# A change to a kernel

A Trainium2 kernel in Tile. Each change is traced through the code before it is run; then its result is given, and at the end why.

## The inputs

From the reference program:

~~~python
kernel_name = 'mk_prb_d2_jaxref_r4_de5c35'
~~~

The reference program's inputs, by name, type and shape:

~~~text
L0_attn_x: float32 [8, 512, 256]
L0_attn_Wq: float32 [256, 1024]
L0_attn_Wk: float32 [256, 1024]
L0_attn_Wv: float32 [256, 1024]
L0_attn_Wproj: float32 [1024, 256]
L0_attn_q_rms_w: float32 [64]
L0_attn_k_rms_w: float32 [64]
L0_attn_omega: float32 [16]
L0_attn_u: float32 [16, 64]
L0_ffn_gate_w: float32 [32, 256]
L0_ffn_gate_b: float32 [32]
L0_ffn_w1: float32 [32, 257, 1024]
L0_ffn_w2: float32 [32, 1025, 256]
L1_attn_W_K: float32 [256, 256]
L1_attn_W_V: float32 [256, 256]
L1_attn_W1: float32 [64, 256]
L1_attn_W2: float32 [256, 64]
L1_attn_m1: float32 [64, 256]
L1_attn_m2: float32 [256, 64]
L1_ffn_router_w: float32 [16, 256]
L1_ffn_router_b: float32 [16]
L1_ffn_w1: float32 [1024, 256]
L1_ffn_b1: float32 [1024]
L1_ffn_w2: float32 [256, 1024]
L1_ffn_b2: float32 [256]
~~~

## The kernel

This version passes the check below. Parts that the changes do not touch are left out, as marked.

~~~python
from contextlib import ExitStack
import concourse.bass as bass
import concourse.tile as tile
from concourse import mybir
from concourse._compat import with_exitstack
from concourse.masks import make_identity
F32 = mybir.dt.float32
BF16 = mybir.dt.bfloat16
AF = mybir.ActivationFunctionType
ALU = mybir.AluOpType
AX = mybir.AxisListType
PSUM = bass.MemoryType.PSUM
# ... lines 13 to 15 left out
NC = C // P
# ... lines 17 to 23 left out
NSP = 3
NSER = 7
E, FH, BPG = 32, 1024, 4
# ... lines 27 to 31 left out
NFC = OUTF // P
# ... lines 33 to 37 left out
    pass
class Op:
    __slots__ = ("eng", "cost", "fn", "deps", "prio", "acq", "rel", "mode", "end", "left", "users",
                 "got", "readers", "last")
class Plan:
    LAT = {"PE": 220, "DVE": 140, "ACT": 140, "POOL": 90, "DMA": 0}
    SWITCH = 96
    SECOND = 57, 104
    def __init__(self, **slots):
        self.ops = []
        self.slots = {k: [(0.0, i) for i in range(n)] for k, n in slots.items()}
        self.tiles = {}
        self.pairs = [[0.0, 0.0] for _ in range(4)]
    def op(self, eng, cost, fn, deps, prio, acq=(), rel=(), mode="F", lat=0):
        o = Op()
        o.eng, o.cost, o.fn, o.prio, o.acq, o.rel, o.mode = eng, cost, fn, prio, acq, rel, mode
        o.deps = list(deps)
        o.end = lat
        self.ops.append(o)
        return o
    def tile(self, r, k=0):
        return self.tiles[r][self.now.got[r][k]]
    def when(self, r):
        if r == "w":
            return sorted((max(p), k) for k, p in enumerate(self.pairs) if None not in p)
        if r == "b":
            return sorted((t, 2 * k + h) for k, p in enumerate(self.pairs)
                          for h, t in enumerate(p) if t is not None)
        return self.slots[r]
    def take(self, r, at):
        if r == "w":
            k = self.when(r)[0][1]
            self.pairs[k] = [None, None]
            return k
        if r == "b":
            def other(k):
                return self.pairs[k // 2][1 - k % 2]
            k = min(self.when(r), key=lambda x: (x[0] > at, other(x[1]) is not None, -(other(x[1]) or 0), x[0]))[1]
            self.pairs[k // 2][k % 2] = None
            return k
        return self.slots[r].pop(0)[1]
    def give(self, r, k, at):
        if r == "w":
            self.pairs[k] = [at, at]
        elif r == "b":
            self.pairs[k // 2][k % 2] = at
        else:
            self.slots[r].append((at, k))
            self.slots[r].sort()
    def emit(self):
        for o in self.ops:
            o.users = []
        for o in self.ops:
            o.left = len(o.deps)
            for d in o.deps:
                d.users.append(o)
        order = sorted(self.ops, key=lambda o: o.prio)
        free = dict.fromkeys(self.LAT, 0.0)
        mode = "F"
        ready = {e: [o for o in order if o.eng == e and not o.left] for e in free}
# ... lines 98 to 103 stand in the diff
            horizon = order[low].prio + self.AHEAD
            best = None
            for e, ops in ready.items():
                pick = None
# ... lines 108 to 114 stand in the diff
                    need = {}
                    for r in o.acq:
                        need[r] = need.get(r, 0) + 1
                    ok = True
                    for r, n in need.items():
                        s = self.when(r)
                        if len(s) < n:
                            ok = False
                            break
                        start = max(start, s[n - 1][0])
                    if ok and e != "PE" and (pick is None or start < pick[0] - 1e-6):
                        pick = (start, o)
                        if start <= free[e]:
                            break
                    if ok and e == "PE":
                        able.append((start, o))
                if able:
                    pick = self.choose(able, free[e], mode)
                if pick and (best is None or pick[0] < best[0]):
                    best = pick
            start, o = best
            cost = o.cost
            if o.eng == "PE":
                if o.mode != mode:
                    cost += self.SWITCH
                    if o.mode == "F":
                        cost += self.SECOND[cost > 700]
                mode = o.mode
            free[o.eng] = start + cost
            o.end += start + cost + self.LAT[o.eng]
            o.got, o.readers, o.last = {}, 0, 0
            for r in o.acq:
                o.got.setdefault(r, []).append(self.take(r, start))
            for r in o.rel:
                k, end = 0, o.end
                if not isinstance(r, str):
                    by, r, k, *n = r
                    by.readers = (by.readers or (n or [1])[0]) - 1
                    by.last = end = max(by.last, end)
                    if by.readers:
                        continue
                    k = by.got[r][k]
                self.give(r, k, end)
            self.now = o
            ready[o.eng].remove(o)
            done.add(id(o))
            left -= 1
            o.fn()
            for x in o.users:
                x.left -= 1
# ... lines 165 to 175 stand in the diff
        can = [o for s, o in able if s <= now + 1e-6]
        alone = mode == "F" and sum(o.mode == "R" for o in can) < 2
        def due(o):
            if o.mode == mode:
                return o.prio - self.SAME
            if "F" not in (o.mode, mode):
                return o.prio - self.OTHER
            return o.prio + self.ALONE * (alone and o.mode == "R")
        best = min(can, key=due)
        return now, best
@with_exitstack
def tile_two_layer_block(
    ctx: ExitStack,
    tc: tile.TileContext,
    x: bass.AP,
    wq: bass.AP,
    wk: bass.AP,
    wv: bass.AP,
    wproj: bass.AP,
    q_rms_w: bass.AP,
    k_rms_w: bass.AP,
    omega: bass.AP,
    u: bass.AP,
    gate_w: bass.AP,
    gate_b: bass.AP,
    ew1: bass.AP,
    ew2: bass.AP,
    a_wk: bass.AP,
    a_w1: bass.AP,
    a_w2: bass.AP,
    router_w: bass.AP,
    router_b: bass.AP,
    f_w1: bass.AP,
    f_b1: bass.AP,
    f_w2: bass.AP,
    f_b2: bass.AP,
    out: bass.AP,
):
    nc = tc.nc
    ctx.enter_context(nc.allow_non_contiguous_dma(reason="small vectors"))
    const = ctx.enter_context(tc.tile_pool(name="const", bufs=1))
    res = ctx.enter_context(tc.tile_pool(name="res", bufs=B))
    ewp = ctx.enter_context(tc.tile_pool(name="ew", bufs=5))
    psum = ctx.enter_context(tc.tile_pool(name="psum", bufs=1, space=PSUM))
    banks = {
        "w": [[psum.tile([P, 512], F32, tag=f"w{k}{h}", name=f"w{k}{h}") for h in range(2)]
              for k in range(4)],
    }
    ident = const.tile([P, P], F32, tag="ident", name="ident")
    make_identity(nc, ident)
    ident16 = const.tile([P, P], BF16, tag="ident16", name="ident16")
    make_identity(nc, ident16)
    later = const.tile([P, T], BF16, tag="later", name="later")
    bst = const.tile([P, NPR, T], BF16, tag="bst", name="bst")
    nhalf = const.tile([P, 8], F32, tag="nhalf", name="nhalf")
    nc.gpsimd.memset(nhalf, -0.5)
    cj = const.tile([P, NT], F32, tag="cj", name="cj")
    nc.gpsimd.iota(cj, pattern=[[-P, NT]], base=MID, channel_multiplier=-1,
                   allow_small_or_imprecise_dtypes=True)
    def rsqrt(pool, src, n, tag):
# ... lines 236 to 249 left out
    with tc.tile_pool(name="pb", bufs=2) as pb, tc.tile_pool(name="pb1", bufs=1) as pb1:
        NU = NPR * NT
# ... lines 252 to 259 left out
        plan.tiles = banks
# ... lines 261 to 265 left out
        def turn_halves(dst, src, one=None, back=False):
# ... lines 267 to 278 left out
        after = mybir.DependencyInfo(mybir.DependencyClass.Sync, mybir.DependencyReason.DATA)
        def cross(dst, lhs, rhs, n, cost, deps, w, acq, rel=()):
            m = Grp()
            def go(part):
                if part == 0:
                    m.outs = dst()
                    m.last = []
                for k in range(n):
                    for i in range(2):
# ... lines 288 to 292 left out
                        if part == 0 and k == n - 1:
                            m.last.append(x.ins.name)
                        if part == 1 and k == 0:
                            tc.add_manual_dep(x.ins, m.seen, after, reason="row halves change")
            a = op("PE", cost, lambda: go(0), deps, w, acq=["w", *acq], mode="R")
            def see():
                x = nc.vector.memset(seen, 0.0)
                m.seen = x.ins.name
                for other in m.last:
                    tc.add_manual_dep(x.ins, other, after, reason="row halves change")
            f = op("DVE", 72, see, [a], w)
            return a, op("PE", cost, lambda: go(1), [f], w, rel=rel, mode="R")
# ... lines 305 to 316 left out
        def row_scales():
# ... lines 318 to 320 left out
            for h in range(2):
                k = slice(h * D, (h + 1) * D)
                for j in range(2):
                    first = NSP * j
                    nc.gpsimd.affine_select(
                        out=rows[k, j, :], in_=rows[k, j, :], compare_op=ALU.is_ge, fill=0.0,
                        base=-first, pattern=[[-2 * NSP, NPR]], channel_multiplier=1,
                    )
                    nc.gpsimd.affine_select(
                        out=rows[k, j, :], in_=rows[k, j, :], compare_op=ALU.is_ge, fill=0.0,
                        base=first + NSP - 1, pattern=[[2 * NSP, NPR]], channel_multiplier=-1,
# ... lines 332 to 346 left out
        op("PE", 4260, warm, (), -30.0, acq=["b"], rel=["b"])
# ... lines 348 to 352 left out
        def load(dst, src, prio, cost=470, acq=(), by="DMA"):
            go = nc.scalar if by == "ACT" else nc.sync
            return op(by, 100 if by == "ACT" else cost, lambda: go.dma_start(dst, src), (), prio,
# ... lines 356 to 373 left out
        v_w = [op("DVE", 70, lambda: nc.vector.tensor_scalar(
            w128[:, 0:1], w128[:, 0:1], D**-0.5, None, ALU.mult), v_w, -9.0)]
# ... lines 376 to 382 left out
        def log1p_steps(z, y, y2, p):
            v = nc.vector
            out = [
                lambda: v.tensor_scalar(y(), z(), 2.0, None, ALU.add),
# ... lines 387 to 391 left out
            for k in range(NSER - 1, -1, -1):
                out.append(lambda k=k: v.scalar_tensor_tensor(
                    p(), p(), 2.0 / (2 * k + 1), (y2 if k else y)(), ALU.add, ALU.mult))
            return out
        oz, oy, oy2 = (om[:, k, :] for k in (1, 2, 3))
        deps = [op("DVE", 86, lambda: nc.vector.scalar_tensor_tensor(
            oz, om[:, 0, :], -1.0, om[:, 0, :], ALU.mult, ALU.min), [v_om], -6.9)]
# ... lines 399 to 401 left out
        deps = [op("DVE", 86, lambda: nc.vector.scalar_tensor_tensor(
            om_sb, om[:, 0, :], 0.0, om_sb, ALU.max, ALU.add), deps, -6.5)]
        v_om = [op("DVE", 86, lambda: nc.vector.tensor_mul(om_sb, om_sb, slope), deps + [v_sl], -6.4,
                   rel=["pr0"])]
# ... lines 406 to 422 left out
        def gate_weights(g, at, behind):
# ... lines 424 to 437 left out
            s = [op("DVE", 334, lambda: nc.vector.tensor_reduce(
                m.un, m.sq[:, :HG], AX.X, ALU.add), [*d, *behind], at + 0.01)]
            d = [op("DVE", 334, lambda: nc.vector.tensor_mul(
                mine, mine, kwb.unsqueeze(1).to_broadcast([P, HG, D])), d, at + 0.015)]
            r = [op("POOL", 1030, lambda: nc.gpsimd.tensor_tensor(m.un, m.un, phalf, ALU.pow),
                    s, at + 0.02)]
            r = [op("DVE", 86, lambda: nc.vector.tensor_scalar(m.un, m.un, U_EPS, None, ALU.max),
                    r, at + 0.03)]
            r = [op("DVE", 86, lambda: nc.vector.reciprocal(m.un, m.un), r, at + 0.04)]
            d = [op("DVE", 598, products, d + s + w_qk[g][:1], at + 0.07)]
            d = [op("DVE", 598, lambda: nc.vector.tensor_reduce(
                m.gw.rearrange("p k h -> p (k h)"), m.sq, AX.X, ALU.add), d, at + 0.08)]
            w_g[g] = [op("DVE", 86, lambda: nc.vector.tensor_mul(
                wvg_sb[:, :, g, GW:], m.gw, m.un.unsqueeze(1).to_broadcast([P, NC, HG])),
                d + r, at + 0.09, rel=["sq"] + (["eh", "gT"] if g == NHG - 1 else []))]
        x_in = {}
        x_T = {}
        def norm_rows(b, at, parts):
# ... lines 456 to 470 left out
            for k, ts in enumerate(parts):
                a_ = at + 0.3 * k
                t0, t1 = ts[0], ts[-1] + 1
                first = -26.0 + k if k < 2 else -23.35
                ld = op("DMA", 470 * len(ts), lambda ts=ts: fetch(ts), (),
                        a_ - 8 if b else first, lat=2000,
# ... lines 477 to 483 left out
                ve = op("DVE", 86, lambda t0=t0, t1=t1: nc.vector.tensor_scalar(
                    m.ve[:, t0:t1], m.mv[:, t0:t1, 1], EPS, None, ALU.add), ag, a_ + 0.02)
# ... lines 486 to 490 left out
                    nb = op("DVE", 86, lambda t0=t0, t1=t1: nc.vector.scalar_tensor_tensor(
                        m.ve[:, t0:t1], m.mv[:, t0:t1, 0], -1.0, m.rs[:, t0:t1],
                        ALU.mult, ALU.mult), [rs], a_ + 0.04)
                for t in ts:
# ... lines 495 to 499 left out
                        xn = op("DVE", 334, lambda t=t: nc.vector.tensor_scalar(
                            m.x[:, t, :], m.x[:, t, :], m.mv[:, t, 0:1], m.rs[:, t : t + 1],
                            ALU.subtract, ALU.mult), [rs], a_ + 0.1)
                    pt = {}
                    def turn(t=t, pt=pt):
                        pt[0] = w_tile()
                        turn_halves(pt[0], m.x[:, t, :])
# ... lines 507 to 512 left out
                    tn = op("PE", 218, turn, [xn], a_ + 0.2, acq=["w"], mode="R")
# ... lines 514 to 531 left out
        tg = op("PE", 150, turn_gw, [v_g, begun], 4.0, acq=["b"], mode="G")
        v_g = op("DVE", 130, lambda: nc.vector.tensor_copy(
            gwT, early.pg[:, : NC * E].rearrange("p (c e) -> p c e", c=NC)), [tg], 4.1, rel=[(tg, "b", 0), "xr"])
# ... lines 535 to 545 left out
        tb = op("PE", 600, turn_eb, [ld], 20.0, acq=["b"], rel=["eh"], mode="G")
        v_eb = op("DVE", 334, lambda: nc.vector.tensor_copy(
            eb1T, early.pe[:, : FH // P * E].rearrange("p (k e) -> p k e", e=E)), [tb], 20.1,
            rel=[(tb, "b", 0)])
        merged = []
        def choose(half, at):
            m = Grp()
            bs = range(half * BPG, (half + 1) * BPG)
            def wide(name):
                return pb.tile([P, T], F32, tag="yT", name=f"{name}_{half}", bufs=NPR * NHG + 3)
            def logits():
                m.lg = b_tile()
                for dc in range(NC):
                    for i, b in enumerate(bs):
# ... lines 560 to 575 left out
            def turn():
                m.pt = b_tile()
                for t in range(NT):
                    nc.tensor.transpose(
                        m.pt[:, t * P : (t + 1) * P], psel[:, half, t * P : (t + 1) * P], ident
                    )
# ... lines 582 to 584 left out
            def merge():
                m.pm = b_tile()
                for t in range(NT):
                    for i, b in enumerate(bs):
# ... lines 589 to 607 left out
            xt = [o for b in bs for two in x_T[b] for o in two]
            d = [op("PE", 1716, logits, xt + [v_g], at, acq=["b"], mode="E")]
            d = [op("ACT", 575, biased, d + v_b, at + 0.1, acq=["yT"], rel=[(d[0], "b", 0)])]
            d = [op("DVE", 598, lambda: nc.vector.tensor_reduce(
                m.nm, m.logit, AX.X, ALU.max, negate=True), d, at + 0.2)]
# ... lines 613 to 618 left out
            d = [op("DVE", 598, lambda: nc.vector.tensor_sub(psel[:, half, :], m.prob, m.rest), d,
                    at + 0.8, rel=["yT"] * 3)]
            d = [op("PE", 436, turn, d, at + 1.0, acq=["b"])]
            d = [op("DVE", 598, out, d, at + 1.1, acq=["yT"], rel=[(d[0], "b", 0)])]
            d = [op("PE", 1720, merge, d, at + 1.3, acq=["b"], rel=["yT"] + ["ew"] * BPG, mode="E")]
            d = [op("DVE", 334, m_out, d, at + 1.4, acq=["xr"], rel=[(d[0], "b", 0)])]
            d = [op("PE", 218, m_turn, d, at + 1.5, acq=["b"], rel=["xr"])]
# ... lines 626 to 640 left out
        def produce(n):
# ... lines 642 to 645 left out
            def project_one(t, w):
# ... lines 647 to 661 left out
                a = op("PE", 1716, q_k, [*x_T[b][t], *w_qk[g]], at + w, acq=["b", "tm"])
                projected.append(a)
                v = op("PE", 876, val, [*x_T[b][t], *w_v[g], *w_g[g]], at + w + 0.01,
# ... lines 665 to 667 left out
            def project_two(t0, w):
# ... lines 669 to 676 left out
                def q_k():
                    two = bank(s.pq)
                    return two
                def val():
                    two = bank(s.pv)
                    return [x[:, : GW + HG] for x in two]
                a0, a = cross(q_k, x_of, lambda k, rows: wqk_sb[rows, k, g, :], NC, 1716,
                              [*x_T[b][t0], *x_T[b][t0 + 1]] + w_qk[g] + vals[-1:], at + w, ["tm"] * 2)
                projected.append(a)
                v0, v = cross(val, x_of, lambda k, rows: wvg_sb[rows, k, g, :], NC, 876,
                              [*x_T[b][t0], *x_T[b][t0 + 1]] + w_v[g] + w_g[g], at + w + 0.01, ["v"] * 2)
                vals.append(v)
                for t in ts:
                    project(t, w + T_W[t - t0], a0, a, v0, v, t > t0)
            def project(t, w, a0, a, v0, v, last, psum="w"):
                cols = slice(t * P, (t + 1) * P)
                def qk_out():
                    s.tm[t] = pb.tile([P, 2 * HG, D], F32, tag="tm", name=f"tm_{n}_{t}")
                    nc.scalar.copy(s.tm[t], s.pq[t].rearrange("p (h d) -> p h d", d=D))
                def square():
                    s.sq[t] = pb.tile([P, 2 * HG, D], F32, tag="sq", name=f"sq_{n}_{t}", bufs=1)
                    nc.scalar.activation(s.sq[t], s.tm[t], AF.Square)
                def v_out():
                    s.v[t] = pb.tile([P, GW], F32, tag="v", name=f"v_{n}_{t}", bufs=2 * NT + 1)
                    nc.scalar.copy(s.v[t], s.pv[t][:, :GW])
                def g_out():
                    if t == 0:
                        s.gl = pb.tile([P, NT * HG], F32, tag="gl", name=f"gl_{n}")
                    nc.vector.tensor_copy(
                        s.gl[:, t * HG : (t + 1) * HG], s.pv[t][:, GW : GW + HG]
                    )
                def total():
                    s.ss[t] = pb.tile([P, 2 * HG], F32, tag="ss", name=f"ss_{n}_{t}")
                    nc.vector.tensor_reduce(s.ss[t], s.sq[t], AX.X, ALU.add)
                def mean():
                    nc.vector.tensor_scalar(s.ss[t], s.ss[t], 1.0 / D, EPS, ALU.mult, ALU.add)
                def root():
                    s.rs[t] = rsqrt(pb, s.ss[t], 2 * HG, "rsqk")
                def scale():
                    nc.vector.tensor_mul(
                        s.tm[t], s.tm[t],
                        s.rs[t].unsqueeze(2).to_broadcast([P, 2 * HG, D]),
                    )
                def g_scale():
                    gl = s.gl[:, t * HG : (t + 1) * HG]
                    nc.vector.tensor_mul(gl, gl, s.rs[t][:, HG:])
                def turn():
                    if t == 0:
                        s.qT = pb.tile([P, NPR, T], F32, tag="qT", name=f"qT_{n}")
                        s.kT = pb.tile([P, NPR, T], F32, tag="kT", name=f"kT_{n}")
                    flat = s.tm[t].rearrange("p h d -> p (h d)")
                    s.pt[t] = w_tile()
                    turn_halves(s.pt[t], flat)
                def q_out(h):
                    nc.scalar.activation(
                        s.qT[:, :, t * P + h * D : t * P + (h + 1) * D],
                        blocks(s.pt[t][h], 2 * NPR)[:, :NPR, :], AF.Copy, scale=w128[:, 0:1],
                    )
                def k_out(h):
                    nc.vector.tensor_scalar(
# ... lines 737 to 750 stand in the diff
                tm = op("DVE", 598, scale, [rt], at + w + 0.3)
                gs = op("DVE", 73, g_scale, [rt, go], at + w + 0.31, rel=["rs"])
                first = ["qk"] if t == 0 else []
                tn = op("PE", 436, turn, [tm], at + w + 1.3, acq=["w"] + first, rel=["tm"],
                        mode="R")
                give = [(tn, "w", 0, 2)]
                q0 = op("ACT", 256, lambda: q_out(0), [tn] + v_w, at + w + 1.4)
                k1 = op("DVE", 201, lambda: k_out(1), [tn] + v_w, at + w + 1.4)
                q1 = op("ACT", 256, lambda: q_out(1), [q0, k1], at + w + 1.4, rel=give)
                k0 = op("DVE", 201, lambda: k_out(0), [q0, k1], at + w + 1.4, rel=give)
                s.vo.append(vo)
                s.ready += [q1, k0]
                s.gs.append(gs)
            def gate(w):
                sh = [P, NT * HG]
                def least():
                    s.gz = pb.tile(sh, F32, tag="gz", name=f"gz_{n}")
                    nc.vector.scalar_tensor_tensor(s.gz, s.gl, -1.0, s.gl, ALU.mult, ALU.min)
                def relu():
                    nc.vector.tensor_scalar(s.gl, s.gl, D**-0.5, 0.0, ALU.mult, ALU.max)
                last = op("DVE", 86, least, s.gs, at + w)
                ex = op("ACT", 174, lambda: nc.scalar.activation(
                    s.gz, s.gz, AF.Exp, scale=D**-0.5), [last], at + w + 0.1)
                re = op("DVE", 86, relu, [last], at + w + 0.1)
                def slopes():
                    s.xg = pb.tile([P, 2, NT, HG], F32, tag="xg", name=f"xg_{n}")
                    nc.vector.tensor_mul(
                        s.xg[:, 0], s.gl.rearrange("p (t h) -> p t h", h=HG),
                        om_sb[:, g * HG : (g + 1) * HG].unsqueeze(1).to_broadcast([P, NT, HG]),
                    )
                def series():
                    s.gy, s.gy2, s.gp = (
                        pb.tile(sh, F32, tag=k, name=f"{k}_{n}") for k in ("gy", "gy2", "gp")
                    )
                steps = log1p_steps(lambda: s.gz, lambda: s.gy, lambda: s.gy2, lambda: s.gp)
                first = steps[0]
                steps[0] = lambda: (series(), first())
                steps += [lambda: nc.vector.tensor_add(s.gl, s.gl, s.gp), slopes]
                deps = [ex, re] + v_om
                for i, f in enumerate(steps):
                    deps = [op("DVE", 86, f, deps, at + w + 0.2 + 0.01 * i,
                               rel=["gl"] if f is slopes else [])]
                def offsets():
                    nc.gpsimd.tensor_tensor(
                        s.xg[:, 1], s.xg[:, 0], cj.unsqueeze(2).to_broadcast([P, NT, HG]),
                        ALU.mult,
                    )
                    s.left = s.xg.rearrange("p a t h -> p a (t h)")
                def part(c):
                    for q in range(NPR):
                        rows = gtm.rearrange("p t h d -> p d t h")
                        r0 = 2 * NSP * q + c
                        nc.gpsimd.tensor_copy(
                            rows[:, r0 : r0 + NSP + 1 : NSP],
                            s.left.rearrange("p a (t q h) -> p q a t h", q=NPR, h=2)[:, q],
                        )
                def rest(c):
                    nxt = pb.tile([P, 2, NT * HG], F32, tag=f"xr{c}", name=f"xr{c}_{n}", bufs=1)
                    for q in range(NPR):
                        rows = gtm.rearrange("p t h d -> p d t h")
# ... lines 811 to 823 left out
                def turn():
                    s.gpt = w_tile()
                    turn_halves(s.gpt, gtm.rearrange("p t h d -> p (t h d)"), ident16)
# ... lines 827 to 834 left out
                tn = op("PE", 220, turn, deps, at + w + 1.2, acq=["w"], rel=["gtm"], mode="R")
# ... lines 836 to 838 left out
                s.ready += [o0, o1]
            s.vo, s.ready, s.gs = [], [], []
# ... lines 841 to 848 left out
        def attend(u):
# ... lines 850 to 871 left out
            def most(h):
# ... lines 873 to 875 left out
                nc.vector.tensor_tensor_reduce(
                    m.p[:, h, :], m.sc[h][:, :w], later[:, T - w :], -1.0, BIG,
                    ALU.add, ALU.min, m.nm[:, h : h + 1],
# ... lines 879 to 881 left out
                    m.sums = pb.tile([P, 2], F32, tag="sums", name=f"sums_{u}", bufs=3)
# ... lines 883 to 893 left out
            def turn():
                if c == 0:
                    pp.tri = pb.tile([P, 2, 2, NTRI, D], F32, tag="prT", name=f"prT_{pr}")
                m.pt = w_tile()
                for h in range(2):
                    turn_halves([x[:, h * (i + 1) * D :] for x in m.pt], m.p[:, h, :], back=True)
# ... lines 900 to 902 left out
                if half:
                    nc.scalar.copy(dst, src)
                else:
                    nc.vector.tensor_copy(dst, src)
            last = ["qk", "gT"] if u % NU == NU - 1 else []
            sc = op("PE", 270 * (i + 1), scores, s.ready + consts, u, acq=["w", "hold"], rel=last, mode="R")
            m0 = op("DVE", 130 + 1.034 * w, lambda: most(0), [sc], u + 0.1, acq=["nm", f"pr{i}"])
            m1 = op("DVE", 130 + 1.034 * w, lambda: most(1), [sc, m0], u + 0.11,
                    rel=[(sc, "w", 0), "hold"])
            e0 = op("ACT", 254 + 0.83 * w, lambda: expo(0), [m0], u + 0.2, acq=["sums"])
            e1 = op("ACT", 254 + 0.83 * w, lambda: expo(1), [m1, e0], u + 0.21, rel=["nm"])
            rc = op("DVE", 71, recip, [e0, e1], u + 0.4, acq=["rinv"], rel=["sums"])
            d0 = op("POOL", 238 + 0.85 * w, lambda: divide(0), [rc], u + 0.5)
            d1 = op("POOL", 238 + 0.85 * w, lambda: divide(1), [rc], u + 0.51, rel=["rinv"])
            first = ["prT"] if c == 0 else []
            tn = op("PE", 219 * (i + 1), turn, [d0, d1], u + 1.9, acq=["w"] + first,
                    rel=[f"pr{i}"], mode="R")
            o0 = op("DVE", 69 + 1.034 * w, lambda: out(0), [tn], u + 1.95, rel=[(tn, "w", 0, 2)])
            o1 = op("ACT", 57 + 0.83 * w, lambda: out(1), [tn], u + 1.95, rel=[(tn, "w", 0, 2)])
            pp.copies += [o0, o1]
            if c == NT - 1:
                def values():
                    pp.yp = b_tile()
                    for j in range(NT):
                        for h in range(2):
                            hh = 2 * q + h
                            nc.tensor.matmul(
                                pp.yp[h * D : (h + 1) * D, j * P :],
                                s.v[j][:, hh * D : (hh + 1) * D],
                                pp.tri[:, :, h, j : j + 4 * (NT - 1 - j) + 1 : 4, :].rearrange(
                                    "p a i f -> p i a f"),
                                start=(j == 0), stop=(j == NT - 1),
                            )
                def y_out():
                    yT[pr] = pb.tile([P, T], F32, tag="yT", name=f"yT_{pr}", bufs=NPR * NHG + 3)
                    nc.scalar.copy(yT[pr], pp.yp)
                done = ["prT"] + (["v"] * NT if q == NPR - 1 else [])
                y = op("PE", 2144, values, pp.copies + s.vo, u + 2.5, acq=["b"], rel=done,
                       mode="C")
                pp.yo = op("ACT", 485, y_out, [y], u + 2.6, acq=["yT"], rel=[(y, "b", 0)])
        xl = {}
        def output(b, tp, w):
            nk = H * D // P
            o = Grp()
            ts = range(2 * tp, 2 * tp + 2)
            def load():
                x1.append(res.tile([P, NT, C], F32, tag="res", name=f"x1_{b}"))
                nc.sync.dma_start(x1[b], x[b].rearrange("(t p) c -> p t c", p=P))
            def project():
                o.po = w_tile()
                return [x[:, :C] for x in o.po]
            def add(i):
                t = ts[i]
                nc.vector.tensor_add(x1[b][:, t, :], o.po[i][:, :C], x1[b][:, t, :])
            if tp == 0:
                xl[b] = op("DMA", 2600, load, vals[2 * NHG * b : 2 * NHG * (b + 1)], w - 2, lat=2000)
            p0, po = cross(project,
                           lambda i, k, rows: yT[b * nk + k][rows, ts[i] * P : (ts[i] + 1) * P],
                           lambda k, rows: wp_sb[rows, k, :], nk, 3450,
                           [pair[b * nk + k].yo for k in range(nk)] + [w_p], w, [],
# ... lines 963 to 969 stand in the diff
            g, part = divmod(m, 4)
            def bias():
                ebias[g] = pb.tile([P, C], F32, tag="b2g", name=f"b2g_{g}", bufs=1)
                for q in range(EPG):
                    nc.sync.dma_start(
                        ebias[g][32 * q : 32 * (q + 1), :],
                        ew2[g * EPG + q, FH, :].partition_broadcast(32),
                    )
            def weights(q):
                e = g * EPG + q
                wt = ewp.tile([P, 1024], F32, tag="ew", name=f"ew_{m}_{q}")
                half = part % 2
                if part < 2:
                    nc.sync.dma_start(
                        wt.rearrange("p (c f) -> p c f", c=NC),
                        ew1[e, 0:C, half * 512 : (half + 1) * 512].rearrange(
                            "(c p) f -> p c f", p=P
                        ),
                    )
                else:
                    nc.sync.dma_start(
                        wt.rearrange("p (c f) -> p c f", f=C),
                        ew2[e, half * 512 : (half + 1) * 512, :].rearrange(
                            "(c p) f -> p c f", p=P
                        ),
                    )
                ew[m, q] = wt
            ops = []
            if part == 0:
                ops.append(op("DMA", 200, bias, (), w - 0.1, acq=["eb"], lat=2000))
            for q in range(EPG):
                ops.append(
                    op("DMA", 2600, lambda q=q: weights(q), (), w, acq=["ew"], lat=2000)
                )
            return ops
        def expert(g, when, ahead):
            s = Grp()
            s.pt = {}
            s.po = {}
            held = None
            out_ops = []
            for half in range(2):
                ld = load_stage(4 * g + half, when[half] - ahead)
                def hidden(half=half):
                    m = 4 * g + half
                    if half == 0:
                        s.h = pb.tile([P, FH], F32, tag="eh", name=f"eh_{g}", bufs=1)
                    s.ph = b_tile()
                    for dc in range(NC):
                        for q in range(EPG):
                            nc.tensor.matmul(
                                s.ph[32 * q : 32 * (q + 1), :], mT[:, dc, g * EPG + q, :],
                                ew[m, q][:, dc * 512 : (dc + 1) * 512],
                                start=(dc == 0), stop=(dc == NC - 1),
                            )
                def h_out(half=half):
                    nc.vector.tensor_copy(s.h[:, half * 512 : (half + 1) * 512], s.ph)
                hd = op("PE", 1716, hidden, ld + merged, when[half], acq=["b"] + ["eh"] * (half == 0),
                        rel=["ew"] * EPG, mode="E")
                ho = op("DVE", 598, h_out, [hd], when[half] + 0.1, rel=[(hd, "b", 0)])
                def turn(half=half):
                    if half == 0:
                        s.hT = pb.tile(
                            [P, FH // P, EPG, 32], F32, tag="ehT", name=f"ehT_{g}", bufs=1
                        )
                    s.pt[half] = b_tile()
                    for c in range(4):
                        k = half * 4 + c
                        nc.tensor.transpose(
                            s.pt[half][:, c * P : (c + 1) * P], s.h[:, k * P : (k + 1) * P], ident
                        )
# ... lines 1041 to 1053 left out
                out_ops.append((ho, turn, bias, gelu))
            acts = []
            for half, (ho, turn, bias, gelu) in enumerate(out_ops):
                tn = op("PE", 436, turn, [out_ops[0][0], out_ops[1][0]], when[2] + 0.01 * half,
# ... lines 1058 to 1060 left out
            for half, (ho, turn, bias, gelu) in enumerate(out_ops):
                gl.append(op("ACT", 586 + 1283 * (1 - half), gelu, acts, when[2] + 0.1 + 0.01 * half))
            prev = []
            for half in range(2):
# ... lines 1065 to 1078 left out
                dn = op("PE", 1716, down, ld + gl, when[3 + half], acq=["b"],
# ... lines 1080 to 1090 left out
        for n in range(NIT):
            produce(n)
            if n == 0:
                begun.deps += grp[0].ready
# ... lines 1095 to 1107 left out
        at = NIT * NU - 26.0
# ... lines 1109 to 1113 left out
        def c_load(name, fn, w, cost):
            def go():
                raw[name] = stage(name)
                fn(raw[name])
            return op("DMA", cost, go, (), w, acq=["ew"], lat=2000)
# ... lines 1119 to 1193 left out
        def turned(cost, fn, deps, w, eng, ecost, out, odeps=(), rel=()):
            box = []
            def go():
                box.append(b_tile())
                fn(box[0])
            a = op("PE", cost, go, deps, w, acq=["b"], rel=rel)
            return op(eng, ecost, lambda: out(box[0]), [a, *odeps], w + 0.1, rel=[(a, "b", 0)])
# ... lines 1201 to 1237 left out
        def turn3(pt):
            r4 = raw["raw4"]
            for k in range(NC):
                nc.tensor.transpose(
                    pt[:, k * HD1 : (k + 1) * HD1], r4[:HD1, k * P : (k + 1) * P],
                    ident[:HD1, :HD1],
                )
            for k in range(NC):
                nc.tensor.transpose(
                    pt[:, c0 + k * NBLK : c0 + (k + 1) * NBLK],
                    r4[:NBLK, C + k * P : C + (k + 1) * P], ident[:NBLK, :NBLK],
                )
            nc.tensor.transpose(
                pt[:, c1 : c1 + NFC], r4[:NFC, 2 * C : 2 * C + P], ident[:NFC, :NFC]
            )
        def out3(pt):
            nc.vector.tensor_copy(cw.aw1T, pt[:, :c0].rearrange("p (c f) -> p c f", c=NC))
            nc.vector.tensor_copy(
                cw.rwT[:, :, :NBLK], pt[:, c0:c1].rearrange("p (c f) -> p c f", c=NC)
            )
            nc.vector.tensor_copy(cw.b1T, pt[:, c1 : c1 + NFC])
        w_s = turned(600, turn3, [l_4], at + 8.0, "DVE", 600, out3, [c_sm])
        def turn4(pt):
            nc.tensor.transpose(pt[:, :P], raw["raw3"][:, NC * C : NC * C + NC * HD1], ident)
        def out4(pt):
            for h in range(2):
                for k in range(NC):
                    nc.vector.tensor_copy(
                        cw.aw2T[h * HD1 : (h + 1) * HD1, k * P : (k + 1) * P],
                        pt[k * HD1 : (k + 1) * HD1, :P],
                    )
        w_a = turned(110, turn4, [l_3], at + 8.2, "DVE", 1000, out4, [c_sm])
        def foldw(pt):
            for dc in range(NC):
                for k in range(NC):
                    nc.tensor.matmul(
                        pt[:, dc * HD1 : (dc + 1) * HD1],
                        raw["raw3"][:, k * C + dc * P : k * C + (dc + 1) * P], cw.aw1T[:, k, :],
                        start=(k == 0), stop=(k == NC - 1),
                    )
        w_f = turned(900, foldw, [l_3, w_s, w_a], at + 9.0, "DVE", 300, lambda pt: nc.vector.tensor_copy(
            cw.fold, pt[:, : NC * HD1].rearrange("p (c f) -> p c f", c=NC)), rel=["ew"])
        joined = {}
        def combine(half, tp, w):
            m = Grp()
            bs = range(half * BPG, (half + 1) * BPG)
            def go():
                m.t = [w_tile(k) for k in range(2)]
                for k in range(2):
                    t = 2 * tp + k
                    for i in range(BPG):
                        rows = slice(i * E, (i + 1) * E)
                        nc.tensor.matmul(
                            m.t[i // 2][i % 2][:, k * C : (k + 1) * C],
                            psel[rows, half, t * P : (t + 1) * P], o_all[rows, half, :],
                            start=True, stop=True,
                        )
            def add(i):
                xb = x1[bs[i]][:, 2 * tp : 2 * tp + 2, :].rearrange("p t c -> p (t c)")
                nc.vector.tensor_add(xb, m.t[i // 2][i % 2], xb)
            deps = experts_out + [o for b in bs for o in resid[b]]
# ... lines 1299 to 1305 stand in the diff
        for tp in range(2):
            combine(1, tp, NIT * NU + CU + tp)
        hA = wqk_sb.rearrange("p a g w -> p (a g w)").rearrange("p (k t) -> p k t", t=T)
        def second(b, w):
            s = Grp()
            even = b % 2 == 0
            held = ["ew"] * 2 if even else ["qk"]
            def norm_tiles():
                s.st = pb.tile([P, NT, nc.vector.BN_STATS_DIM], F32, tag="ast", name=f"cst_{b}")
                s.mv = pb.tile([P, NT, nc.vector.BN_AGGR_DIM], F32, tag="amv", name=f"cmv_{b}")
                s.ve = pb.tile([P, NT], F32, tag="ave", name=f"cve_{b}")
                s.rs = pb.tile([P, NT], F32, tag="ars", name=f"crs_{b}")
                if even:
                    s.xn = stage(f"xn2_{b}").rearrange("p (t c) -> p t c", c=C)
                    s.xT = stage(f"xT2_{b}").rearrange("p (c t) -> p c t", t=T)
                else:
                    s.xn = pb.tile([P, NT, C], F32, tag="kT", name=f"xn2_{b}")
                    s.xT = pb.tile([P, NC, T], F32, tag="qT", name=f"xT2_{b}")
            d = [op("DVE", 1, norm_tiles, joined[b], w, acq=[*held, "ln"])]
            ag = []
            for t in range(NT):
                st = op("DVE", 334, lambda t=t: nc.vector.bn_stats(s.st[:, t, :], x1[b][:, t, :]),
                        d, w + 0.01 * t)
                ag.append(op("DVE", 86, lambda t=t: nc.vector.bn_aggr(s.mv[:, t, :], s.st[:, t, :]),
                             [st], w + 0.01 * t))
            ve = op("DVE", 86, lambda: nc.vector.tensor_scalar(
                s.ve, s.mv[:, :, 1], EPS, None, ALU.add), ag, w + 0.05)
            rs = op("POOL", 1030, lambda: nc.gpsimd.tensor_tensor(
                s.rs, s.ve, nhalf[:, :NT], ALU.pow), [ve], w + 0.06)
            xn, bias2 = [], []
            for t in range(NT):
                xn.append(op("DVE", 334, lambda t=t: nc.vector.tensor_scalar(
                    s.xn[:, t, :], x1[b][:, t, :], s.mv[:, t, 0:1], s.rs[:, t : t + 1],
                    ALU.subtract, ALU.mult), [rs], w + 0.1 + 0.01 * t,
                    rel=["ln"] if t == NT - 1 else []))
                bias2.append(op("POOL", 600, lambda t=t: nc.gpsimd.tensor_tensor(
                    x1[b][:, t, :], x1[b][:, t, :], cw.b2, ALU.add), [xn[t], c_ve], w + 2.0 + t))
            xT = []
            for dc in range(NC):
                def turn(pt, dc=dc):
                    for t in range(NT):
                        nc.tensor.transpose(
                            pt[:, t * P : (t + 1) * P], s.xn[:, t, dc * P : (dc + 1) * P], ident
                        )
                def out(pt, dc=dc):
                    if dc:
                        nc.scalar.copy(s.xT[:, dc, :], pt)
                    else:
                        nc.vector.tensor_copy(s.xT[:, dc, :], pt)
                xT.append(turned(436, turn, xn, w + 0.5 + 0.1 * dc, "ACT" if dc else "DVE",
                                 485 if dc else 598, out))
            def logits(pt):
                for dc in range(NC):
                    for q in range(NT):
                        nc.tensor.matmul(
                            pt[32 * q : 32 * (q + 1), :P], cw.rwT[:, dc, :],
                            s.xT[:, dc, q * P : (q + 1) * P],
                            start=(dc == 0), stop=(dc == NC - 1),
                        )
            def biased(pt):
                s.lt = pb.tile([P, P], F32, tag="clt", name=f"clt_{b}", bufs=1)
                nc.vector.tensor_scalar(s.lt, pt[:, :P], cw.rb, None, ALU.add)
# ... lines 1368 to 1371 left out
            a = op("PE", 440, lg_go, xT + [w_s], w + 1.0, acq=["b"], mode="E")
# ... lines 1373 to 1377 left out
            a = pl = op("PE", 109, lg_turn, [a], w + 1.3, acq=["b"], rel=["clt"])
# ... lines 1379 to 1385 left out
            a = op("DVE", 170, lambda: nc.vector.tensor_sub(
                s.lg, lgv(), s.mx.unsqueeze(2).to_broadcast([P, NT, NBLK])), [a], w + 1.41,
                rel=[(pl, "b", 0)])
            a = op("ACT", 200, lambda: nc.scalar.activation(s.lg, s.lg, AF.Exp), [a], w + 1.42)
            a = op("DVE", 170, lambda: nc.vector.tensor_reduce(s.sm, s.lg, AX.X, ALU.add), [a], w + 1.43)
            a = op("DVE", 160, lambda: nc.vector.reciprocal(s.sm, s.sm), [a], w + 1.44)
            a = op("DVE", 170, lambda: nc.vector.tensor_mul(
                s.pp[:, :, :NBLK], s.lg, s.sm.unsqueeze(2).to_broadcast([P, NT, NBLK])), [a], w + 1.45)
            a = [op("DVE", 110, lambda t=t: nc.vector.max(s.m8[:, t, :], s.pp[:, t, :NBLK]), [a],
                    w + 1.46) for t in range(NT)]
            a = op("DVE", 160, lambda: nc.vector.tensor_copy(
                s.v8[:, :, :TOPK], s.m8[:, :, :TOPK]), a, w + 1.47)
            a = [op("DVE", 110, lambda t=t: nc.vector.match_replace(
                s.rp[:, t, :], s.v8[:, t, :], s.pp[:, t, :], -16.0), [a], w + 1.48) for t in range(NT)]
            off = op("DVE", 160, lambda: nc.vector.tensor_scalar(
                cw.off[b % 2][:, :, :NBLK], s.rp[:, :, :NBLK], 0.0, None, ALU.is_ge), [*a, c_mk],
                w + 1.49, acq=["off"], rel=["rt"])
# ... lines 1403 to 1427 left out
            a = op("PE", 230, m_go, [off], w + 2.5, acq=["b"], rel=["off"])
            mk = op("ACT", 485, lambda: out5(boxm[0]), [a], w + 2.6, acq=["v"], rel=[(a, "b", 0)])
            pa = op("PE", 900, narrow, xT + [w_f], w + 3.0, acq=["b"], mode="C")
# ... lines 1431 to 1433 left out
            for kp in range(NFC // 2):
# ... lines 1435 to 1459 left out
                last = [*held, "v"] if kp == NFC // 2 - 1 else []
                a = op("PE", 2 * (4 * 429 + 214), hidden, xT + w_1 + [mk, pa], w + 3.5 + 0.8 * kp,
                       acq=["w", "hold"], rel=last)
# ... lines 1463 to 1467 left out
            for t in range(2):
# ... lines 1469 to 1494 left out
                go = op("PE", 430, start, [gl, w_a, *hid], w + 7.0 + 1.8 * t, acq=["w"],
                       rel=["v"] if t else [], mode="R")
                for h in range(2):
                    done = (["hA"] if even else ["yT"] * NFC) if t and h else []
                    a = op("PE", NFC * 430, lambda h=h, f=down: f(h), [go] + w_2,
                           w + 7.01 + 1.8 * t + 0.9 * h, rel=done)
                    o = op("DVE", 334, lambda h=h, f=out: f(h), [a] + bias2,
                           w + 7.1 + 1.8 * t + 0.9 * h, acq=["v"], rel=[(go, "w", 0)] if h else [])
# ... lines 1503 to 1507 left out
        eng = {mybir.EngineType.PE, mybir.EngineType.DVE, mybir.EngineType.Activation,
               mybir.EngineType.Pool}
        with tc.manual_schedule(engines=eng):
# ... lines 1511 to 1539 left out
~~~

## The check

Each version is built for the chip and then run in the instruction-level simulator with its race detector on. The run must end, and the outputs must be finite and agree with the reference within bounds. A version can fail by a data race, a semaphore race, a deadlock, NaN or inf, wrong values, a read of memory that it has not written, or a refusal by the build. The simulator fills memory that was never written with NaN and refuses most reads of bytes that still belong to an earlier tile. Tile gives a tile its slot at its first write; tiles of one tag take their slots in the order in which the code first writes them, while other ready work may be reordered; a deadlock over slots is found when the kernel is built.

## Change 1, to the kernel above

~~~diff
--- before.py
+++ after.py
@@ -98,6 +98,11 @@
         left = len(order)
         done = set()
         low = 0
+        def turn(o):
+            gives = any(not isinstance(r, str) for r in o.rel)
+            return o.prio - self.RELIEF * (gives and o.eng != "PE")
+        for ops in ready.values():
+            ops.sort(key=turn)
         while left:
             while id(order[low]) in done:
                 low += 1
@@ -108,7 +113,7 @@
                 able = []
                 for o in ops:
                     if o.prio > horizon:
-                        break
+                        continue
                     start = free[e]
                     for d in o.deps:
                         start = max(start, d.end)
@@ -165,11 +170,12 @@
                 if not x.left:
                     q = ready[x.eng]
                     k = len(q)
-                    while k and q[k - 1].prio > x.prio:
+                    while k and turn(q[k - 1]) > turn(x):
                         k -= 1
                     q.insert(k, x)
         self.end = max(o.end for o in order)
     AHEAD = 12.0
+    RELIEF = 0.3
     SAME, OTHER, ALONE = 0.5, 0.5, 0.0
     def choose(self, able, free, mode):
         now = max(free, min(s for s, _ in able))
@@ -737,14 +743,14 @@
                         s.kT[:, :, t * P + h * D : t * P + (h + 1) * D],
                         blocks(s.pt[t][h], 2 * NPR)[:, NPR:, :], w128[:, 1:2], None, ALU.mult,
                     )
-                cp = op("ACT", 485, qk_out, [a], at + w + 0.05, rel=[(a0, psum, 0)] if last else [])
+                cp = op("ACT", 485, qk_out, [a], at + w + 0.05, rel=[(a0, psum, 0, 1 + (psum == "w"))])
                 sq = op("ACT", 575, square, [cp], at + w + 0.1, acq=["sq"])
                 if n == 0 and t == NT - 1:
                     for c in consts[2:]:
                         c.deps.append(sq)
                 vo = op("ACT", 272, v_out, [v], at + w + 0.1)
                 first = ["gl"] if t == 0 else []
-                go = op("DVE", 73, g_out, [v, vo], at + w + 0.1, acq=first, rel=[(v0, psum, 0)] if last else [])
+                go = op("DVE", 73, g_out, [v, vo], at + w + 0.1, acq=first, rel=[(v0, psum, 0, 1 + (psum == "w"))])
                 ss = op("DVE", 598, total, [sq], at + w + 0.2, acq=["ss"], rel=["sq"])
                 mn = op("DVE", 77, mean, [ss], at + w + 0.21)
                 rt = op("POOL", 1650, root, [mn], at + w + 0.22, acq=["rs"], rel=["ss"])
@@ -963,7 +969,7 @@
                            ["yT"] * nk if tp else [])
             for i in range(2):
                 resid.setdefault(b, []).append(op("DVE", 334, lambda i=i: add(i), [xl[b], po],
-                                                  w + 0.1, rel=[(p0, "w", 0)] if i else []))
+                                                  w + 0.1, rel=[(p0, "w", 0, 2)]))
         ew = {}
         ebias = {}
         def load_stage(m, w):
@@ -1299,7 +1305,8 @@
             a = op("PE", 900, go, deps, w, acq=["w"] * 2, mode="Q")
             for i, b in enumerate(bs):
                 joined.setdefault(b, []).append(
-                    op("DVE", 598, lambda i=i: add(i), [a], w + 0.1 + 0.01 * i,
+                    op("DVE", 598, lambda i=i: add(i), [a, *(joined[bs[i - 1]][-1:] if i % 2 else [])],
+                       w + 0.1 + 0.01 * i,
                        rel=[(a, "w", i // 2)] if i % 2 else []))
         for tp in range(2):
             combine(0, tp, NIT * NU - 12.0 + tp)
~~~

### Trace

1. The diff, hunk by hunk.
 - Emit, set-up: a local `turn(o)` gives `prio - RELIEF` to every op off PE whose `rel` holds a tuple. The ready lists are sorted by it.
 - Scan: `break` on `o.prio > horizon` becomes `continue`.
 - Insertion into ready lists compares `turn`. `RELIEF = 0.3` is a class constant.
 - `cp` and `go` in `project`: every call now releases `(a0, psum, 0, 1 + (psum == "w"))`, and the same with `v0`. This touches the pairs `w{k}{h}` or a single bank.
 - `output`: both adds release `(p0, "w", 0, 2)`.
 - `combine`: the odd add gains a dependence on the even add before it.
 No tile, shape, pool tag, operand or engine instruction is added.

2. The scan. Lists are no longer sorted by `prio`, so an op with prio 12.2 above the low mark and turn 11.9 could stand ahead of one with prio 12.0. A `break` there would hide the second op; `continue` passes over only the first. `order[low]` still comes from the prio-sorted `order`, so the horizon is unchanged. Insertion compares `turn(q[k - 1]) > turn(x)`, the same key as the initial sort. `rel` entries are strings or tuples, so `not isinstance(r, str)` is defined for each. `self.RELIEF` is found on the class at call time.

3. Reader counts in `project_two`. `project` runs for two t with the same `a0` and `v0`. Emission of `a0` sets `readers = 0`. First `cp`: `(0 or 2) - 1 = 1`, so `continue`, nothing given. Second `cp`: `(1 or 2) - 1 = 0`, so `k = by.got["w"][0]` and `give` at `by.last`, the later of both ends. `cross` takes `acq=["w", *acq]` on the first op, so `got["w"]` has entry 0. For `v0` the two `go` ops do the same. The pair is returned once, whichever t comes first.

4. Are all readers of the V pair covered by `go` alone? `v_out` on ACT reads `s.pv[t]` too. `go` has deps `[v, vo]`, so it is emitted after `vo` of its own t. Two `go` ops mean two `vo` ops have been emitted. The Q/K pair has `qk_out` as its only printed reader, and the new form is stricter than releasing only when `last`.

5. Single-token path. `project_one` takes `acq=["b", "tm"]`, and its call of `project` is in lines left out. With `psum` other than "w" the count is 1, so `(0 or 1) - 1 = 0` gives the bank at once. With "b" this agrees with `a`'s acquisition; the call itself is not printed.

6. Could `turn` let one op overtake a sibling that reads the same bank?
 - `combine`: the odd add has turn `w + 0.11 - 0.3`, the even `w + 0.1`. Unfixed, the odd add would free the pair first, and another matmul could be emitted into bank 0 of it. The new dependence names `joined[bs[i - 1]][-1:]`. For i=1 that is the i=0 op just appended; for i=3 it is i=2. In the second `tp` the list's last element is again this call's op. Closed.
 - `output`: both adds carry tuples and a count of 2, so either order is sound.
 - q0, k1, q1, k0: q1 and k0 each depend on `[q0, k1]` and share count 2.
 - `most`: m1 depends on `[sc, m0]`.
 - `o0`, `o1` in `attend`: count 2.

7. The last stage in `second` is the unpatched shape: `rel=[(go, "w", 0)] if h else []` without a dependence between the halves. h=0 has prio `w + 7.1 + 1.8t`; h=1 has `0.9` more and relief 0.3, so it is still 0.6 later. The `down` ops on PE share `[go] + w_2`, and `choose` takes the lower prio, so h=0's matmul ends first. Both adds share `bias2` and acquire "v", so h=0's start is no later and it stands first in the list. 0.9 exceeds 0.3, which keeps the old order.

8. Ops that create a tile for later siblings. `g_out` at t=0 makes `s.gl`. Its siblings now all carry relief, whereas only last tokens did in the w path before; without the widened `rel`, t=1's `go` would have gained 0.3 over t=0's. With equal relief, order rests on prio and on `vo`. Only t=0 acquires "gl"; a slot missing there would let t=1 go first. Slots come back at `slopes` of an older group, ordinarily well before. The planner's numbers cannot be formed from the printed lines, so this stays a small risk. `pp.tri` is made by a PE `turn` at c=0; PE gets no relief, and attend's relieved ops shift equally for every unit.

9. Can the new emission order make a race or a deadlock? The closures run in one order, and a dependent is inserted only after `x.left` reaches 0. Tile puts semaphores on reads and writes of the fixed PSUM tiles, so a reused pair waits for both engines' readers. The Trainium skill says that two engines on one bank and quadrant collide; those waits cover that. `cross` keeps its fence: part 0, then `see` with manual deps on `m.last`, then part 1 with a dep on `m.seen`. `f` has deps `[a]` and the second op `[f]`, untouched by `turn`, so row halves in one bank stay separated. Slots for "tm", "v", "qk", "yT" are given only when their releasing op is emitted.

10. Could the planner stall with `best` None? The pair now returns only after both readers, and those need only copies already enabled: `cp` acquires nothing, `go` only "gl" at t=0. Neither needs the pair itself, so no printed cycle closes. `gz` and `xg` have no acquire of their own, but `xg` has two slots and its Pool readers have prios far below group n+2's; 0.3 is small beside that distance.

11. Weighing. No certain fault is found. The riskiest new ordering is the odd `combine` add, closed by its new dependence; next is the unguarded pair in `second`, closed by 0.9 against 0.3. What is left is a slot or creation-order accident in unseen lines under the reshuffled plan. The forecast is a pass.

Verdict before the run: it passes the check (chance of passing: 82 in 100).

### Result

The version passed the check.

## Why change 1 passed

A near version failed with a data race:

~~~text
PsumBankConflict: PSUM bank conflict (core 0): PE WRITE(w10_69) and the earlier PE WRITE(w10_69) both use PSUM bank 2, partitions 0-31, and nothing orders them: the earlier instruction is PE instruction #1609 and engine PE is only synchronized with PE instructions through #1594. PSUM collision: two Tensor Engine matmuls from different row tiles (stationary operands at SBUF partitions 64 and 0, tiling mode 64x128) write the same PSUM bank quadrant (partitions 0-127 and 0-127) without ordering. The PE array runs different row tiles of one tiling mode concurrently; on trn2 this is NRT error 1004 (PSUM_COLLISION) at 4 or more fp32 columns per matmul and silently wrong sums at 1-2 columns.
[cut]
~~~

From that version to this one:

~~~diff
--- before.py
+++ after.py
@@ -744,5 +744,5 @@
                         blocks(s.pt[t][h], 2 * NPR)[:, NPR:, :], w128[:, 1:2], None, ALU.mult,
                     )
-                cp = op("ACT", 485, qk_out, [a], at + w + 0.05, rel=[(a0, psum, 0)] if last else [])
+                cp = op("ACT", 485, qk_out, [a], at + w + 0.05, rel=[(a0, psum, 0, 1 + (psum == "w"))])
                 sq = op("ACT", 575, square, [cp], at + w + 0.1, acq=["sq"])
                 if n == 0 and t == NT - 1:
@@ -751,5 +751,5 @@
                 vo = op("ACT", 272, v_out, [v], at + w + 0.1)
                 first = ["gl"] if t == 0 else []
-                go = op("DVE", 73, g_out, [v, vo], at + w + 0.1, acq=first, rel=[(v0, psum, 0)] if last else [])
+                go = op("DVE", 73, g_out, [v, vo], at + w + 0.1, acq=first, rel=[(v0, psum, 0, 1 + (psum == "w"))])
                 ss = op("DVE", 598, total, [sq], at + w + 0.2, acq=["ss"], rel=["sq"])
                 mn = op("DVE", 77, mean, [ss], at + w + 0.21)
@@ -970,5 +970,5 @@
             for i in range(2):
                 resid.setdefault(b, []).append(op("DVE", 334, lambda i=i: add(i), [xl[b], po],
-                                                  w + 0.1, rel=[(p0, "w", 0)] if i else []))
+                                                  w + 0.1, rel=[(p0, "w", 0, 2)]))
         ew = {}
         ebias = {}
@@ -1306,5 +1306,6 @@
             for i, b in enumerate(bs):
                 joined.setdefault(b, []).append(
-                    op("DVE", 598, lambda i=i: add(i), [a], w + 0.1 + 0.01 * i,
+                    op("DVE", 598, lambda i=i: add(i), [a, *(joined[bs[i - 1]][-1:] if i % 2 else [])],
+                       w + 0.1 + 0.01 * i,
                        rel=[(a, "w", i // 2)] if i % 2 else []))
         for tp in range(2):
~~~

`turn` moves an op off PE with a tuple in `rel` forward by 0.3. `self.give` runs when that op is emitted, so a sibling reader without a tuple can be overtaken and the pair handed out while its read is still unemitted.

Of the readers that the repair touches, only the `last` `cp` and `go`, the second add of `output` and the odd adds of `combine` carried tuples in the near version. In `output` both adds have priority `w + 0.1`, so the second moved ahead. A later matmul could then enter the pair with no wait on the remaining reader, and so none on the matmuls behind it.

The message shows that gap: on `w10_69`, PE is synchronized only through #1594, while the earlier write is #1609, with row tiles at 64 and 0. The rule comes from the message and the skill pages: TensorE writes from different row tiles of one tiling mode into one bank quadrant need ordering. The Tile notes add that queue order is not enough there.

Here `1 + (psum == "w")` and the count 2 give the pair back only after both readers, and `joined[bs[i - 1]][-1:]` puts the even add first in `combine`. The message names the bank, `w10`, which is the first bank of pair 1 by the tag `w{k}{h}`, but not the ops that wrote it. Tiling mode 64x128 makes `project_two` or `output` the likely earlier writer, since `combine` uses slices of E = 32 rows.

On a chip. No chip run of this version is shown, and a pass in the simulator leaves that open.

The trace in hindsight. The forecast was right. Steps 3, 4 and 6 decided it: two readers counted, `vo` covered by `go`, and the odd add held behind the even one.

Step 8, "only last tokens did in the w path before", is false: before change 1 no op carried relief, as `turn(o)` did not exist; that state is the near version's.

Step 6's `w + 0.11 - 0.3` against `w + 0.1` is the first pair; the second is `w + 0.13 - 0.3` against `w + 0.12`, with the same outcome.

Step 9 gave only collisions between two engines and the fence inside `cross`; the near run's collision was PE against PE.

The pass settles the doubts of steps 8 and 10 for the simulator. Steps 5, 8 and 11 rested partly on left-out lines.

To carry over. When a planner's priority gains a bonus for ops that release a buffer, check every buffer with several readers: where the bonus exceeds the priority gap between them, its release must count all of them, or depend on the others, because emission order no longer protects it. For PSUM written by TensorE from different row tiles, a reader missed this way also removes the ordering between the two matmuls.
